# A change to a kernel

A Trainium2 kernel in raw Bass. Each change is traced through the code before it is run; then its result is given, and at the end why.

## The inputs

From the reference program:

~~~python
kernel_name = 'mk_gps_d1_gnn_r32_85af66'
~~~

The reference program's inputs, by name, type and shape:

~~~text
x: float32 [3125, 256]
src: int32 [50000]
dst: int32 [50000]
L0_gnn_W1: float32 [256, 128]
L0_gnn_b1: float32 [128]
L0_gnn_W2: float32 [128, 256]
L0_gnn_b2: float32 [256]
L0_mix_t: float32 [4]
L0_mix_w_qkv: float32 [256, 384]
L0_mix_mem_kv: float32 [2, 4, 32, 4]
L0_mix_w_out: float32 [128, 256]
L0_mix_b_out: float32 [256]
L0_mix_g_out: float32 [256]
L0_mix_g_pre: float32 [256]
L0_ffn_router_w: float32 [8, 256]
L0_ffn_w1: float32 [8, 256, 256]
L0_ffn_b1: float32 [8, 256]
L0_ffn_w2: float32 [8, 256, 256]
L0_ffn_b2: float32 [8, 256]
~~~

## The kernel

This version passes the check below. Parts that the changes do not touch are left out, as marked.

~~~python
from contextlib import ExitStack
import concourse.bass as bass
from concourse import mybir
ALU = mybir.AluOpType
ACT = mybir.ActivationFunctionType
AX = mybir.AxisListType
F32 = mybir.dt.float32
BF16 = mybir.dt.bfloat16
F16 = mybir.dt.float16
F32R = mybir.dt.float32r
I32 = mybir.dt.int32
P = 128
NODES, DIM, HID, EDGES = 3125, 256, 128, 50000
HEADS, HEAD_DIM, MEM = 4, 32, 4
EXPERTS = 8
W = 5
PT = 125
C = 5
SLOTS = C * W
WINDOWS = NODES // W
# ... lines 21 to 23 left out
STEPS = 1024
CH = STEPS // P
KEYS = SLOTS * W
NO_NODE = 4000
NO_KEY = 1000.0
UNIT = 8
GROUP = 4
UNITS = P // UNIT
PAIR = 2
BUFFERS = 2
SPILLED = CH - BUFFERS
SECOND_ORDER = [*range(SPILLED, CH), *range(SPILLED)]
# ... lines 36 to 48 stand in the diff
    def __init__(self, eng, sem):
        self.eng, self.sem, self.n, self.base = eng, sem, 0, 0
    def did(self, ins):
        ins.then_inc(self.sem, 1)
        self.n += 1
    def wait(self):
        self.eng.wait_ge(self.sem, self.base + self.n)
    def enter(self, i, per):
        self.start, self.per, self.base = self.n, per, i * per
    def leave(self, count):
        assert self.n - self.start == self.per, (self.n - self.start, self.per)
        self.n, self.base = self.start + count * self.per, 0
def gps_layer(nc, x, src, dst, gnn_w1, gnn_b1, gnn_w2, gnn_b2, w_qkv, mem_kv, w_out, b_out, g_out,
              g_pre, router_w, moe_w1, moe_b1, moe_w2, moe_b2, out):
    ctx = ExitStack()
    with ctx:
        def sb(name, shape, dt, scope=ctx):
            return scope.enter_context(nc.sbuf_tensor(name, shape, dt))
        def sem(name):
            return ctx.enter_context(nc.semaphore(name))
        psA, psB, psC, psD = (ctx.enter_context(nc.psum_tensor(f"ps{n}", [P, 1024], F32)) for n in "ABCD")
# ... lines 70 to 75 left out
        acc = sb("acc", [P, SLOTS, DIM], F32)
# ... lines 77 to 100 left out
        with ExitStack() as st:
            used = 0
            def early(name, shape, dt):
                nonlocal used
                size = {F32: 4, I32: 4, F16: 2, BF16: 2}[dt]
# ... lines 106 to 109 left out
            def up_to(offset, name):
                nonlocal used
                assert used <= offset, (name, used, offset)
# ... lines 113 to 121 left out
            prev_dst = early("prev_dst", [P, TCH], I32)
            prev_w = early("prev_w", [P, TCH], I32)
# ... lines 124 to 161 left out
            e_dst = early("e_dst", [P, TCH, P], I32)
            e_src = early("e_src", [P, TCH, P], I32)
            dst_w = early("dst_w", [P, TCH, P], I32)
            src_w = early("src_w", [P, TCH, P], I32)
            src_c = early("src_c", [P, TCH, P], I32)
# ... lines 167 to 170 left out
            xn = early("xn", [P, SLOTS, DIM], F32)
            up_to(COUNTS_AT + 2 * COUNTS_BYTES, "qkv")
            qkv = early("qkv", [P, SLOTS, QKV + 1], F32)
            mix = qkv[:, :, HID:QKV]
        with ExitStack() as st:
            part2 = sb("part2", [P, 2, CH, W * HID], F16, st)
            post = sb("post", [P, W * HID], F32, st)
            aggT = sb("aggT", [P, W, P], F32, st)
            experts_from = st.pop_all()
            hs2 = sb("hs2", [P, SLOTS, 2, HID], F16, st)
            hot = sb("hot", [P, 2, UNIT // PAIR, 2, P, PAIR], BF16, st)
            sum_both = sb("sum_both", [P, 2, 2 * HID], F32, st)
# ... lines 183 to 189 stand in the diff
            sb("before_b2", [P, HS2_BYTES], mybir.dt.uint8, st)
            b2_rows = sb("b2_rows", [P, EXPERTS, DIM], F32, st)
            sb("before_w1", [P, COUNTS_AT - SUMS_BYTES - HS2_BYTES - EXPERTS * DIM * 4], mybir.dt.uint8, st)
            with ExitStack() as late:
                with ExitStack() as raw:
                    w1_raw = sb("w1_raw", [P, EXPERTS, 2, DIM], F32, raw)
                w1_split = sb("w1_split", [P, 2, EXPERTS, 2, DIM], F32R, late)
                with ExitStack() as tokens:
                    rows = sb("rows", [P, C, W, ROW], F32, tokens)
                    tokT = sb("tokT", [P, 2, W * PT], F32, tokens)
# ... lines 200 to 207 stand in the diff
                w2_raw = sb("w2_raw", [P, EXPERTS, 2, DIM], F32, raw)
            w2_lo = sb("w2_lo", [P, EXPERTS, 2, DIM], F32R, st)
            w2_hi = sb("w2_hi", [P, EXPERTS, 2, DIM], F32R, st)
            row_of = sb("row_of", [P, SLOTS], F32, st)
            before = sb("before", [P, P], BF16, st)
            all_ones = sb("all_ones", [P, P], BF16, st)
            member = sb("member", [P, W, EXPERTS], BF16, st)
            members = sb("members", [P, EXPERTS], F32, st)
            passed = sb("passed", [P, EXPERTS], BF16, st)
            region_at = sb("region_at", [P, EXPERTS], F32, st)
            logit = sb("logit", [P, W, EXPERTS], F32, st)
            top = sb("top", [P, W, 8], F32, st)
# ... lines 220 to 223 left out
            pick = sb("pick", [P, 2, W, EXPERTS], F32, st)
            picked = sb("picked", [P, 2, W, EXPERTS], F32, st)
            place_of = sb("place_of", [P, W, EXPERTS], F32, st)
            place_f = sb("place_f", [P, 2, W], F32, st)
            place = sb("place", [P, 2, SLOTS], I32, st)
            upto = sb("upto", [1, EXPERTS, EXPERTS], F32, st)
            tiles_f = sb("tiles_f", [1, EXPERTS], F32, st)
            tiles_i = sb("tiles_i", [1, EXPERTS], I32, st)
            tiles_n = sb("tiles_n", [1, EXPERTS], F32, st)
            tiles_sq = sb("tiles_sq", [1, EXPERTS, EXPERTS], F32, st)
            tiles_end = sb("tiles_end", [1, EXPERTS], F32, st)
            past_e = sb("past_e", [1, MOE_TILES, EXPERTS], F32, st)
            past_n = sb("past_n", [1, MOE_TILES, EXPERTS], F32, st)
            tile_e = sb("tile_e", [1, MOE_TILES], F32, st)
            tile_n = sb("tile_n", [1, MOE_TILES], F32, st)
# ... lines 239 to 254 stand in the diff
        in_x = sem("in_x")
        in_w = sem("in_w")
        in_w1, in_w2 = sem("in_w1"), sem("in_w2")
        vector_done = sem("vector_done")
        scalar_done = sem("scalar_done")
        ident_ok = sem("ident_ok")
        q_ready = sem("q_ready")
        q_spread = sem("q_spread")
        q_used = sem("q_used")
        window_node_hot_ok = sem("window_node_hot_ok")
        sel_ok = sem("sel_ok")
        step_degree_in = sem("step_degree_in")
# ... lines 267 to 323 left out
        weights_in_row = sem("weights_in_row")
# ... lines 325 to 328 left out
        spread = sem("spread")
        tok_transposed = sem("tok_transposed")
        slots_in = [sem(f"slots_in{b}") for b in range(X_BUFS)]
        slots_transposed = sem("slots_transposed")
        slots_high_ok = sem("slots_high_ok")
        slots_low_ok = sem("slots_low_ok")
        in_b2 = sem("in_b2")
        b2_added = sem("b2_added")
        w1_now_ok = sem("w1_now_ok")
        gate_row_ok = sem("gate_row_ok")
        gate_ok = sem("gate_ok")
# ... lines 340 to 350 stand in the diff
        hs_high_ok = sem("hs_high_ok")
        hs_low_ok = sem("hs_low_ok")
        max_ok = sem("max_ok")
        max_in = sem("max_in")
        pow_ok = sem("pow_ok")
        pow_in = sem("pow_in")
        scale_ok = sem("scale_ok")
        second_sums_ok = sem("second_sums_ok")
        second_in = sem("second_in")
        second_ok = sem("second_ok")
        stored = sem("stored")
# ... lines 362 to 364 left out
        TOKEN_PARTS = ((0, 0, W, psA[:, 0:W * P]), (1, 0, 3, psA[:, W * P:8 * P]), (1, 3, W, psC[:, DIM:2 * DIM]))
        LOGITS, RANKS, TOTAL = psC[0:PT, 512:512 + W * EXPERTS], psC[0:PT, 576:576 + W * EXPERTS], psC[0:1, 640:640 + EXPERTS]
        NODE_ORDER = (4, 0, 1, 2, 3)
        def w2_out(d):
            return psB[0:PT, DIM * d:DIM * d + DIM] if d < 4 else psC[0:PT, 0:DIM]
        x_v = x.rearrange("(c p m) f -> p c (m f)", p=PT, m=W)
        acc_v = acc[:, :, :].rearrange("p (c m) f -> p c (m f)", m=W)
        def sum_bank(g, d):
            return (psB[:, 0:512], psB[:, 512:1024], psC[:, 0:512])[g][:, 2 * HID * (d % 2):2 * HID * (d % 2) + 2 * HID]
        def sum_part(part, k, g):
            return part2[:, part, k, 2 * HID * g:2 * HID * g + HID * len(SUM_GROUPS[g])]
        def sum_parts(g):
            return (psB[:, 0:512], psB[:, 512:1024], psC[:, 0:2 * HID])[g].rearrange("p (d q f) -> p d q f", q=2, f=HID)
# ... lines 378 to 380 left out
        def _(sp):
# ... lines 382 to 384 left out
            sp.wait_ge(pads, 3)
            for e_sb, e in ((e_dst, dst), (e_src, src)):
                sp.dma_start(e_sb[:, 0:TCH - 1, :], e[0:full * P].rearrange("(c p e) -> p c e", p=P, e=P)).then_inc(in_edges, 16)
                sp.dma_start(e_sb[0:n_last, TCH - 1, :], e[full * P:(full + n_last) * P].rearrange("(p e) -> p e", e=P)).then_inc(in_edges, 16)
                sp.dma_start(e_sb[n_last:n_last + 1, TCH - 1, 0:tail], e[(full + n_last) * P:EDGES].rearrange("(p e) -> p e", p=1)).then_inc(in_edges, 16)
            ends = dst[0:(EDGES // P) * P].rearrange("(t e) -> t e", e=P)[:, P - 1:P]
            sp.dma_start(prev_dst[1:P, 0:1], ends[0:P - 1, :], allow_slow_non_contiguous=True).then_inc(in_edges, 16)
            for c in range(1, TCH):
                k = P if c < TCH - 1 else TLAST
                sp.dma_start(prev_dst[0:k, c:c + 1], ends[c * P - 1:c * P - 1 + k, :],
                             allow_slow_non_contiguous=True).then_inc(in_edges, 16)
            for lo, hi in ((0, 112), (112, PT)):
                sp.dma_start(acc_v[lo:hi], x_v[lo:hi]).then_inc(in_x, 16)
            loads = [
# ... lines 399 to 404 left out
                (b1_all[:, :], gnn_b1.rearrange("(a f) -> a f", a=1).to_broadcast([P, HID])),
                (b2_all[:, :], gnn_b2.rearrange("(a f) -> a f", a=1).to_broadcast([P, DIM])),
                (bout_all[:, :], b_out.rearrange("(a f) -> a f", a=1).to_broadcast([P, DIM])),
                (gout_all[:, :], g_out.rearrange("(a f) -> a f", a=1).to_broadcast([P, DIM])),
# ... lines 409 to 413 left out
            for to, frm in loads:
                sp.dma_start(to, frm).then_inc(in_w, 16)
            assert len(loads) == 14
            sp.wait_ge(zeros_ok, 1)
            sp.wait_ge(in_x, 32)
            for e in range(EXPERTS + 1):
                size = REGION if e < EXPERTS else SLOT
                run = 136
                sp.dma_start(slots[REGION * e:REGION * e + size, :].rearrange("(p s) f -> p (s f)", p=P).rearrange("p (a b) -> p a b", b=run),
                             zeros[:, 0:run].unsqueeze(1).to_broadcast([P, size * ROW // P // run, run])).then_inc(zeroed, 16)
            for k in range(SPILLED):
                if k == 1:
                    sp.wait_ge(acc_mixed, C)
                    sp.dma_start(w2_raw[:, :, :, :].rearrange("p e k f -> p (e k) f"), moe_w2.rearrange("e (k p) f -> p (e k) f", p=P)).then_inc(in_w2, 16)
                sp.wait_ge(counts_ok, UNITS * (k + 1))
                sp.dma_start(kept[k], counts[:, k % BUFFERS].rearrange("p s j -> p (s j)")).then_inc(kept_ok[k], 16)
            for k in range(SPILLED):
                sp.wait_ge(kept_ok[k], 16)
                sp.wait_ge(summed, SG * (CH + k + 1))
                sp.dma_start(counts[:, (SPILLED + k) % BUFFERS].rearrange("p s j -> p (s j)"),
                             kept[k]).then_inc(back_ok[k], 16)
            sp.wait_ge(summed, SG * (2 * CH - 1))
# ... lines 436 to 441 stand in the diff
                at = sp.value_load(tab_r[0:1, n:n + 1], min_val=0, max_val=EXPERTS * REGION)
                if n >= X_BUFS:
                    sp.wait_ge(slots_transposed, n - X_BUFS + 1)
# ... lines 445 to 462 stand in the diff
        def _(pool):
            pool.memset(e_dst[:, TCH - 1, :], NO_NODE).then_inc(pads, 1)
            pool.memset(e_src[:, TCH - 1, :], 0).then_inc(pads, 1)
            pool.memset(prev_dst[:, :], 0).then_inc(pads, 1)
            pool.memset(zeros[:, :], 0).then_inc(zeros_ok, 1)
            kw = dict(allow_small_or_imprecise_dtypes=True)
            pool.iota(t_of[:, :], [[P, TCH]], base=0, channel_multiplier=1, **kw).then_inc(consts, 1)
            pool.iota(iota_s[:, :], [[1, STEPS]], base=0, channel_multiplier=0, **kw).then_inc(consts, 1)
            pool.iota(t_of16[:, :], [[P, TCH]], base=0, channel_multiplier=1, **kw).then_inc(consts, 1)
            pool.iota(s_of[:, :], [[P, CH]], base=0, channel_multiplier=1, **kw).then_inc(consts, 1)
            pool.iota(ident_row[:, :], [[1, P]], base=0, channel_multiplier=0, **kw).then_inc(consts, 1)
            pool.iota(ident_col[:, :], [[0, 1]], base=0, channel_multiplier=1, **kw).then_inc(consts, 1)
            pool.iota(iota_j[:, :, :], [[1, P], [0, PAIR]], base=0, channel_multiplier=0, **kw).then_inc(consts, 1)
            pool.memset(ones16[:, :], 1.0).then_inc(consts, 1)
# ... lines 477 to 482 stand in the diff
                pool.wait_ge(place_ok, c + 1)
                for d in range(W):
                    for j in range(2):
# ... lines 486 to 497 stand in the diff
        @block.vector
        def _(v):
            st = Steps(v, vector_done)
            v.wait_ge(in_edges, IN_EDGES)
            v.wait_ge(consts, CONSTS)
            st.did(v.tensor_scalar(dst_w[:], e_dst[:], 1.0 / W, -0.4, ALU.mult, ALU.add))
            st.did(v.tensor_scalar(src_w[:], e_src[:], 1.0 / W, -0.4, ALU.mult, ALU.add))
            st.did(v.tensor_scalar(prev_w[:], prev_dst[:], 1.0 / W, -0.4, ALU.mult, ALU.add))
            v.tensor_scalar(ident[:], ident_row[:], ident_col[:], None, ALU.is_equal).then_inc(ident_ok, 1)
            st.did(v.tensor_scalar(diag[:], ident_row[:], ident_col[:], 1.0 / P, ALU.is_equal, ALU.mult))
            st.wait()
            st.did(v.scalar_tensor_tensor(q_r[:], dst_w[:], -float(W), e_dst[:], ALU.mult, ALU.add))
            st.did(v.tensor_tensor(q_wt[:], dst_w[:], t_of[:, :].unsqueeze(2).to_broadcast([P, TCH, P]), ALU.add))
            st.did(v.scalar_tensor_tensor(src_d[:], src_w[:], -float(W), e_src[:], ALU.mult, ALU.add))
# ... lines 512 to 515 left out
            st.did(v.scalar_tensor_tensor(q_b[:], src_c[:], -float(PT), src_w[:], ALU.mult, ALU.add))
            st.did(v.scalar_tensor_tensor(src_slot[:], src_c[:], float(W), src_d[:], ALU.mult, ALU.add))
# ... lines 518 to 520 left out
            st.did(v.scalar_tensor_tensor(q_key[:], src_slot[:], float(W), q_r[:], ALU.mult, ALU.add))
# ... lines 522 to 524 left out
            v.nop().then_inc(q_ready, 1)
            v.wait_ge(in_x, 32)
            for n in range(SLOTS):
                st.did(v.bn_stats(stats[0:PT, n, :], acc[0:PT, n, :]))
            v.wait_ge(q_spread, 1)
            v.tensor_tensor(outside[:], psA[:], iota_s[:], ALU.not_equal).then_inc(q_used, 1)
# ... lines 531 to 534 left out
            v.scalar_tensor_tensor(key, outside[:].rearrange("p (g s) -> p g s", s=PAIR), NO_KEY,
                                   psC[:].rearrange("p (g s) -> p g s", s=PAIR), ALU.mult, ALU.add).then_inc(q_used, 1)
            v.wait_ge(q_spread, 4)
            v.tensor_copy(brow, psD[:].rearrange("p (g s) -> p g s", s=PAIR)).then_inc(q_used, 1)
# ... lines 539 to 549 left out
            for n in range(SLOTS):
                v.tensor_scalar(xn[0:PT, n, :], acc[0:PT, n, :], mv[0:PT, n, 0:1], rstd[0:PT, n:n + 1],
# ... lines 552 to 562 left out
            for d in range(W):
                v.tensor_scalar(r_hot[:, d, :], r_in[:], float(d), None, ALU.is_equal).then_inc(window_node_hot_ok, 1)
# ... lines 565 to 575 left out
            def hot_unit(slot, column):
                pairs = UNIT // PAIR
                val = places[:, column // PAIR:column // PAIR + pairs].rearrange("p g w s -> p (g w) s")
                v.tensor_tensor(hot[:, slot].rearrange("p g w n s -> p (g w) n s"), iota_j[:, :, :].unsqueeze(1).to_broadcast([P, 2 * pairs, P, PAIR]),
                                val.unsqueeze(2).to_broadcast([P, 2 * pairs, P, PAIR]), ALU.is_equal).then_inc(hot_ready, 1)
            qv = qkv[0:PT, :, 0:HID].rearrange("p n (h d) -> p n h d", h=HEADS)
            qr = qred[0:PT, :].rearrange("p (n h) -> p n h", h=HEADS)
            def q_block(c):
                sl = slice(W * c, W * c + W)
                return qv[:, sl], qr[:, sl], qr[:, sl].unsqueeze(3).to_broadcast([PT, W, HEADS, HEAD_DIM])
# ... lines 586 to 593 left out
            def block_done(c):
# ... lines 595 to 597 left out
                v.tensor_tensor(h, h, dinv[0:PT, W * c:W * c + W].unsqueeze(2).to_broadcast([PT, W, HID]), ALU.mult).then_inc(hs_ok, 1)
# ... lines 599 to 604 left out
            def add_xn(c):
                a = acc[0:PT, W * c:W * c + W, :]
                v.tensor_tensor(a, a, xn[0:PT, W * c:W * c + W, :], ALU.add).then_inc(xn_free, 1)
            def add_b2(c):
                a = acc[0:PT, W * c:W * c + W, :]
                v.wait_ge(xn_free, c + 1)
                v.tensor_tensor(a, a, b2_all[0:PT, :].unsqueeze(1).to_broadcast([PT, W, DIM]), ALU.add).then_inc(acc_xn_ok, 1)
            def add_mix(c):
# ... lines 613 to 618 left out
                a = acc[0:PT, W * c:W * c + W, :]
# ... lines 620 to 651 left out
            def make_scale(layer):
                st.did(v.tensor_reduce(hs_max[0:PT, 0:1], hs_max[0:PT, 1:C + 1], AX.X, ALU.max))
                st.wait()
                v.nop().then_inc(max_ok, 1)
                v.wait_ge(max_in, layer + 1)
                st.did(v.tensor_reduce(top_hs[:, 0:1], psD[0:1, 768:768 + PT], AX.X, ALU.max))
# ... lines 658 to 660 left out
                bits = top_hs[:, :].bitcast(I32)
                st.did(v.tensor_scalar(bits[:, 1:2], bits[:, 0:1], 0xFF << 23, None, ALU.bitwise_and))
                st.wait()
                st.did(v.tensor_scalar(bits[:, 2:3], bits[:, 1:2], -1.0, float((2 * 127 + 14) << 23), ALU.mult, ALU.add))
                st.did(v.tensor_scalar(bits[:, 3:4], bits[:, 1:2], float((14 - 7) << 23), None, ALU.subtract))
                st.wait()
                v.nop().then_inc(pow_ok, 1)
                v.wait_ge(pow_in, layer + 1)
                st.did(v.tensor_copy(scale[:, :], psD[:, 896:898]))
                st.wait()
                v.nop().then_inc(scale_ok, 1)
            def hs_low(c, n):
                v.wait_ge(hs_high_ok, n + 1)
                v.scalar_tensor_tensor(hs2[0:PT, bass.ds(W * c, W), 1, :], hs[0:PT, bass.ds(W * c, W), :], scale[0:PT, 0:1],
                                       hs2[0:PT, bass.ds(W * c, W), 0, :], ALU.mult, ALU.subtract).then_inc(hs_low_ok, 1)
            v.wait_ge(attention_pe, 2)
            kv_ = qkv[0:PT, :, HID:2 * HID]
            for c in range(C):
                kc = kv_[:, W * c:W * c + W, :]
                v.tensor_tensor(kc, kc, psA[0:PT, 256:256 + HID].unsqueeze(1).to_broadcast([PT, W, HID]), ALU.subtract).then_inc(k_sub, 1)
            v.nop().then_inc(attention_dve, 1)
# ... lines 682 to 704 left out
            v.tensor_copy(wr[:], psD[:, 0:2 * EXPERTS].rearrange("p (k e) -> p k e", k=2)).then_inc(router_ok, 1)
            v.tensor_copy(eb1[:], psD[:, 128:128 + 2 * EXPERTS]).then_inc(router_ok, 1)
            v.wait_ge(attention_pe, 5)
            v.tensor_copy(wmix[:], psB[:, 256:256 + DIM]).then_inc(attention_dve, 1)
            for g, (n0, tiles) in enumerate(TILE_GROUPS):
                v.wait_ge(attended, g + 1)
                v.tensor_tensor(mix[0:PT, n0:n0 + tiles, :], (psC, psB)[g % 2][0:PT, 0:DIM * tiles].rearrange("p (t f) -> p t f", f=DIM),
                                bout_all[0:PT, :].unsqueeze(1).to_broadcast([PT, tiles, DIM]), ALU.add).then_inc(attended_ok, 1)
# ... lines 713 to 716 left out
            v.nop().then_inc(merge_used, 1)
            v.nop().then_inc(hs_ok, 1)
# ... lines 719 to 731 left out
            for layer in range(2):
# ... lines 733 to 766 left out
                if layer == 0:
                    for c in range(C):
                        v.wait_ge(hs_ok, c + (C + 1))
                        dv = dinv[0:PT, W * c:W * c + W].unsqueeze(2).to_broadcast([PT, W, HID])
                        v.wait_ge(merged, c + 1)
                        v.scalar_tensor_tensor(post_v, (psD, psA)[c % 2][0:PT, 0:W * HID].rearrange("p (d f) -> p d f", d=W), scale[0:PT, 1:2],
                                               hs[0:PT, W * c:W * c + W, :], ALU.mult, ALU.add).then_inc(merge_used, 1)
                        v.wait_ge(merge_used, c + 2)
                        st.did(v.tensor_tensor(post_v, post_v, dv, ALU.mult))
                        st.wait()
                        st.did(v.tensor_tensor(post_v, post_v, b1_all[0:PT, :].unsqueeze(1).to_broadcast([PT, W, HID]), ALU.add))
                        st.wait()
                        v.scalar_tensor_tensor(hs[0:PT, bass.ds(W * c, W), :], post_v, 0.0, dv, ALU.max, ALU.mult).then_inc(hs_ok, 1)
                        v.wait_ge(hs_ok, c + (C + 2))
                        st.did(v.tensor_reduce(hs_max[0:PT, bass.ds(c + 1, 1)], hs[0:PT, bass.ds(W * c, W), :].rearrange("p d f -> p (d f)"),
                                               AX.X, ALU.max))
                    st.wait()
                    make_scale(1)
# ... lines 785 to 791 stand in the diff
            st.did(v.memset(passed[:], 0.0))
            st.did(v.tensor_tensor(upto[:], ident_row[0:1, 0:EXPERTS].unsqueeze(1).to_broadcast([1, EXPERTS, EXPERTS]),
                                   ident_row[0:1, 0:EXPERTS].unsqueeze(2).to_broadcast([1, EXPERTS, EXPERTS]), ALU.is_le))
            v.wait_ge(w_hi_ok, 2)
            v.tensor_tensor(w1_split[:, 0], w1_raw[:], w1_split[:, 1].bitcast(F32), ALU.subtract).then_inc(w_lo_ok, 1)
            st.wait()
            def router(c):
                v.wait_ge(logit_in, c + 1)
                st.did(v.tensor_copy(logit[0:PT], LOGITS.rearrange("p (n e) -> p n e", e=EXPERTS)))
                st.wait()
                for d in range(W):
# ... lines 803 to 807 left out
                st.wait()
                for j in range(2):
                    st.did(v.tensor_tensor(pick[0:PT, j], ident_row[0:PT, 0:EXPERTS].unsqueeze(1).to_broadcast([PT, W, EXPERTS]),
                                           topi[0:PT, :, j:j + 1].to_broadcast([PT, W, EXPERTS]), ALU.is_equal))
                st.wait()
                v.tensor_tensor(member[0:PT], pick[0:PT, 0], pick[0:PT, 1], ALU.add).then_inc(member_ok, 1)
                v.wait_ge(prob_exp, c + 1)
                st.did(v.tensor_scalar(gap[0:PT], odds[0:PT], 1.0, None, ALU.add))
                st.wait()
                st.did(v.reciprocal(share[0:PT, 0], gap[0:PT]))
                st.wait()
# ... lines 819 to 826 stand in the diff
                v.wait_ge(rank_in, c + 1)
                st.did(v.tensor_tensor(place_of[0:PT], RANKS.rearrange("p (n e) -> p n e", e=EXPERTS),
                                       region_at[0:PT].unsqueeze(1).to_broadcast([PT, W, EXPERTS]), ALU.add))
                st.did(v.tensor_reduce(members[0:PT], member[0:PT].rearrange("p n e -> p e n"), AX.X, ALU.add))
                st.wait()
                v.tensor_tensor(passed[0:PT], passed[0:PT], members[0:PT], ALU.add).then_inc(members_ok, 1)
                st.did(v.tensor_tensor(picked[0:PT], pick[0:PT], place_of[0:PT].unsqueeze(1).to_broadcast([PT, 2, W, EXPERTS]), ALU.mult))
                st.wait()
                st.did(v.tensor_reduce(place_f[0:PT], picked[0:PT], AX.X, ALU.add))
                st.wait()
                v.tensor_copy(place[0:PT, :, W * c:W * c + W], place_f[0:PT]).then_inc(place_ok, 1)
            st.wait()
            for c in range(C):
                a = acc[0:PT, W * c:W * c + W, :]
                tok = rows[0:PT, c]
# ... lines 842 to 863 left out
                v.tensor_tensor(a, a, tok[:, :, 0:DIM], ALU.add).then_inc(acc_tok_ok, 1)
# ... lines 865 to 875 left out
            st.did(v.tensor_tensor(tiles_sq[:], upto[:], tiles_n[:, :].unsqueeze(1).to_broadcast([1, EXPERTS, EXPERTS]), ALU.mult))
# ... lines 877 to 879 left out
            st.did(v.tensor_tensor(past_e[:], tiles_end[:, :].unsqueeze(1).to_broadcast([1, MOE_TILES, EXPERTS]),
                                   ident_row[0:1, 0:MOE_TILES].unsqueeze(2).to_broadcast([1, MOE_TILES, EXPERTS]), ALU.is_le))
            st.wait()
            st.did(v.tensor_reduce(tile_e[:], past_e[:], AX.X, ALU.add))
            st.did(v.tensor_tensor(past_n[:], past_e[:], tiles_n[:, :].unsqueeze(1).to_broadcast([1, MOE_TILES, EXPERTS]), ALU.mult))
            st.wait()
            v.tensor_scalar(tab_e[:], tile_e[:], EXPERTS - 1.0, None, ALU.min).then_inc(table_ok, 1)
            st.did(v.tensor_reduce(tile_n[:], past_n[:], AX.X, ALU.add))
            st.wait()
            st.did(v.tensor_tensor(tile_n[:], ident_row[0:1, 0:MOE_TILES], tile_n[:], ALU.subtract))
            st.did(v.tensor_scalar(tile_at_r[:], tile_e[:], float(REGION), None, ALU.mult))
            st.wait()
# ... lines 892 to 897 stand in the diff
                    n = t + 2
                    v.wait_ge(slots_high_ok, n + 1)
                    if n >= 2:
                        v.wait_ge(upped, 2 * n - 2)
                    v.tensor_tensor(xT_lo[:, n % 2], psA[:, 512 * (n % 2):512 * (n % 2) + 512].rearrange("p (k s) -> p k s", k=2),
# ... lines 903 to 912 stand in the diff
                    v.wait_ge(hidden_high_ok, n + 1)
                    v.tensor_tensor(h_lo[:, n % 2], g_sb[:, n % 2], h_hi[:, n % 2].bitcast(F32), ALU.subtract).then_inc(hidden_low_ok, 1)
                if t >= 0:
                    v.wait_ge(gate_ok, t + 1)
                    if t == 0:
# ... lines 918 to 937 stand in the diff
            for q, ps in ((q_wt, psA), (q_r, psB), (q_key, psC), (q_b, psD)):
                for half in range(2):
                    for c in range(TCH):
                        k = P if c < TCH - 1 else TLAST
                        m = pe.matmul(ps[:, 512 * half:512 * half + 512], q[0:k, c, :], tile_at[0:k, c, 512 * half:512 * half + 512],
                                      start=(c == 0), stop=(c == TCH - 1))
                m.then_inc(q_spread, 1)
            pe.wait_ge(q_used, 1)
            for k in range(CH):
                for c in range(TCH):
                    n = P if c < TCH - 1 else TLAST
# ... lines 949 to 972 left out
            def project(n):
# ... lines 974 to 979 left out
                for k in range(2):
                    m = pe.matmul(psC[0:PT, 512 * (n % 2):512 * (n % 2) + 512], xnT[:, n % 2, k, :], wcat[:, k, :], start=(k == 0), stop=(k == 1))
# ... lines 982 to 994 left out
            for n in range(SLOTS):
# ... lines 996 to 1000 left out
                if n >= FIRST:
                    for j in range(2):
                        g = 2 * (n - FIRST) + j
                        build(g, j, (n - FIRST) % 2, (psA, psD)[(n - FIRST) % 2])
            def spread_scale(layer):
                pe.wait_ge(max_ok, layer + 1)
                pe.transpose(psD[0:1, 768:768 + PT], hs_max[0:PT, 0:1], ident[0:PT, 0:PT]).then_inc(max_in, 1)
                pe.wait_ge(pow_ok, layer + 1)
                pe.matmul(psD[:, 896:898], ones_row[:, :], top_hs[:, 2:4], start=True, stop=True).then_inc(pow_in, 1)
# ... lines 1010 to 1030 left out
            def q_transposes(g):
# ... lines 1032 to 1034 left out
                for t in range(tiles):
                    m = pe.transpose(psD[:, 512 * (g % 2) + PT * t:512 * (g % 2) + PT * t + PT], qkv[0:PT, n0 + t, 0:HID], ident[0:PT, 0:PT])
                m.then_inc(q_transposed, 1)
            for k in range(2):
                pe.transpose(psD[:, EXPERTS * k:EXPERTS * k + EXPERTS], rw_nat[:, P * k:P * k + P], ident[0:EXPERTS, 0:EXPERTS])
            pe.transpose(psD[:, 128:128 + 2 * EXPERTS], eb1_nat[:], ident[0:2 * EXPERTS, 0:2 * EXPERTS]).then_inc(router_in, 1)
# ... lines 1041 to 1044 left out
            for g, (n0, tiles) in enumerate(TILE_GROUPS):
# ... lines 1046 to 1050 left out
                for t in range(tiles):
                    m = pe.matmul((psC, psB)[g % 2][0:PT, DIM * t:DIM * t + DIM], qT[:, g % 2, PT * t:PT * t + PT], wmix[:], start=True, stop=True)
                m.then_inc(attended, 1)
            SUM_LIST = [(g, a, d) for g, ds in enumerate(SUM_GROUPS) for a in range(SLOTS) for d in ds]
            def add_sum(buf, i, nth):
                g, a, d = SUM_LIST[i]
                first, last = d == SUM_GROUPS[g][0], d == SUM_GROUPS[g][-1]
# ... lines 1058 to 1063 left out
                if a == SLOTS - 1 and last:
                    m.then_inc(summed, 1)
            def merge(c, used, ps=psD):
                pe.wait_ge(merge_used, used)
                for lo, hi in ((0, 512), (512, W * HID)):
                    for k in range(CH):
                        for part in range(2):
                            m = pe.matmul(ps[0:PT, lo:hi], sel[:, k, bass.ds(PT * c, PT)], part2[:, part, k, lo:hi],
                                          start=(k == 0 and part == 0), stop=(k == CH - 1 and part == 1))
                m.then_inc(merged, 1)
            pe.wait_ge(consts, 9)
            pe.nop().then_inc(second_in, 1)
            pe.wait_ge(attended_ok, len(TILE_GROUPS))
            for layer in range(2):
                if layer == 0:
                    for k in range(CH):
                        pe.wait_ge(counts_ok, UNITS * (k + 1))
                        due = 0
                        for j in range(2 * UNITS if k < CH - 1 else 0):
                            g = 2 * UNITS * (k + 1) + j
                            build(g, j, j // 2 % 2, (psA, psD)[j // 2 % 2])
# ... lines 1085 to 1091 left out
                    for c in range(C):
                        merge(c, max(c, 1), (psD, psA)[c % 2])
# ... lines 1094 to 1101 left out
            def merge_transposed(c):
                if c:
                    pe.wait_ge(second_sums_ok, 2 * c)
                for d in range(W):
                    o = psD[:, PT * d:PT * d + PT] if d < 4 else psD[:, 512:512 + PT]
# ... lines 1107 to 1124 left out
            def token_transposes(c):
# ... lines 1126 to 1128 left out
                for j in range(2 * W):
                    if j == 8:
                        pe.wait_ge(second_ok, W * min(c + 1, C - 1) + 1)
                    o = psA[:, P * j:P * j + PT] if j < 8 else psC[:, DIM + P * (j - 8):DIM + P * (j - 8) + PT]
                    m = pe.transpose(o, rows[0:PT, c, j % W, P * (j // W):P * (j // W) + P], ident[0:PT, 0:PT])
# ... lines 1134 to 1143 left out
            def ranks(c):
                pe.wait_ge(member_ok, c + 1)
                pe.matmul(RANKS, before[0:PT, 0:PT], member[0:PT, :, :].rearrange("p n e -> p (n e)"), start=True, stop=False, skip_group_check=True)
                if c:
                    pe.wait_ge(members_ok, c)
                    pe.matmul(RANKS.rearrange("p (n e) -> p n e", e=EXPERTS), all_ones[0:PT, 0:PT], passed[0:PT, :].unsqueeze(1).to_broadcast([PT, W, EXPERTS]),
                              start=False, stop=False, skip_group_check=True)
                for d in range(W - 1):
                    m = pe.matmul(RANKS[:, EXPERTS * (d + 1):].rearrange("p (n e) -> p n e", e=EXPERTS), all_ones[0:PT, 0:PT],
                                  member[0:PT, d:d + 1, :].to_broadcast([PT, W - 1 - d, EXPERTS]), start=False, stop=d == W - 2, skip_group_check=True)
# ... lines 1154 to 1173 left out
            def expert_of(n):
                return pe.value_load(tab_e[0:1, n:n + 1], min_val=0, max_val=EXPERTS - 1)
            for t in range(-2, MOE_TILES):
                if t + 2 < MOE_TILES:
                    n = t + 2
                    pe.wait_ge(slots_in[n % X_BUFS], 16 * (n // X_BUFS + 1))
                    if n >= 2:
                        pe.wait_ge(slots_low_ok, n - 1)
                    for q in range(2):
                        for k in range(2):
                            at = 512 * (n % 2) + SLOT * k + P * q
                            m = pe.transpose(psA[:, at:at + P], xs[:, n % X_BUFS, q, P * k:P * k + P], ident[:, :])
                    m.then_inc(slots_transposed, 1)
                if 0 <= t + 1 < MOE_TILES:
# ... lines 1188 to 1199 left out
                if t >= 0:
                    e = expert_of(t)
                    pe.wait_ge(hidden_low_ok, t + 1)
                    if t >= 2:
                        pe.wait_ge(y_ok, 2 * t - 2)
                    for q in range(2):
                        o = (psC, psD)[q][:, 512 * (t % 2):512 * (t % 2) + DIM]
                        for i, (a, b) in enumerate(THREE):
                            for k in range(2):
                                m = pe.matmul(o, (h_hi, h_lo)[a][:, t % 2, k, P * q:P * q + P],
                                              (w2_hi, w2_lo)[b][:, bass.ds(e, 1), k, :].rearrange("p a f -> p (a f)"), start=(i == 0 and k == 0), stop=(i == 2 and k == 1))
                        m.then_inc(down, 1)
        @block.scalar
        def _(act):
# ... lines 1214 to 1227 left out
            def take_counts(unit):
# ... lines 1229 to 1233 left out
                act.copy(counts[:, k % BUFFERS, UNIT * u:UNIT * u + UNIT, :].rearrange("p (h s) j -> p h (s j)", h=2),
                         (psA, psD)[unit % 2][:, :].rearrange("p (h x) -> p h x", h=2)[:, :, 0:GROUP * KEYS]).then_inc(counts_ok, 1)
            xn_copy(0)
            for n in range(SLOTS):
# ... lines 1238 to 1240 left out
                act.copy(hs[0:PT, n, :], psC[0:PT, 512 * (n % 2):512 * (n % 2) + HID]).then_inc(projected_h_ok, 1)
                act.activation(qkv[0:PT, n, 0:QKV], psC[0:PT, 512 * (n % 2) + HID:512 * (n % 2) + 512], ACT.Copy,
# ... lines 1243 to 1257 left out
            def hs_high(layer):
                act.wait_ge(scale_ok, layer + 1)
                with act.Fori(0, C) as c:
                    act.activation(hs2[0:PT, bass.ds(W * c, W), 0, :], hs[0:PT, bass.ds(W * c, W), :], ACT.Copy, scale=scale[0:PT, 0:1]).then_inc(hs_high_ok, 1)
# ... lines 1262 to 1267 left out
            for g, (n0, tiles) in enumerate(TILE_GROUPS):
# ... lines 1269 to 1271 left out
                act.copy(qT[:, g % 2, 0:PT * tiles], psD[:, 512 * (g % 2):512 * (g % 2) + PT * tiles]).then_inc(q_transposed_ok, 1)
# ... lines 1273 to 1305 left out
            def agg_copy(c):
                act.wait_ge(merged, C + c + 1)
                act.wait_ge(second_in, c + 1)
                act.copy(aggT[:, 0:4, 0:PT], psD[:, 0:4 * PT].rearrange("p (d q) -> p d q", d=4)).then_inc(second_sums_ok, 1)
                act.copy(aggT[:, 4, 0:PT], psD[:, 512:512 + PT]).then_inc(second_sums_ok, 1)
# ... lines 1311 to 1342 left out
            for t in range(-2, MOE_TILES):
                if t + 2 < MOE_TILES:
# ... lines 1345 to 1349 left out
                    e = act.value_load(tab_e[0:1, n:n + 1], min_val=0, max_val=EXPERTS - 1)
                    act.copy(w1_now[:, n % 2], w1_split[:, :, bass.ds(e, 1), :, :].rearrange("p s a k f -> p s (a k) f")).then_inc(w1_now_ok, 1)
                    sa.did(act.copy(bias_now[:, n % 2, :], eb1[:, bass.ds(2 * e, 2)]))
                    sa.wait()
                if 0 <= t + 1 < MOE_TILES:
# ... lines 1355 to 1366 left out
_OUTS = [((NODES, DIM), 'float32')]
def kernel(**inputs):
# ... lines 1369 to 1374 left out
    for name in _INS:
        a = _np.ascontiguousarray(inputs[name])
        arrays[f"in_{name}_dram"] = a
        args.append(nc.dram_tensor(f"in_{name}_dram", a.shape, _mybir.dt.from_np(a.dtype), kind="ExternalInput").ap())
    for i, (shape, dtype) in enumerate(_OUTS):
        dt = _mybir.dt.from_np(_np.dtype(dtype))
        args.append(nc.dram_tensor(f"out_{i}_dram", shape, dt, kind="ExternalOutput").ap())
# ... lines 1382 to 1385 left out
~~~

## The check

Each version is built for the chip and then run in the instruction-level simulator with its race detector on. The run must end, and the outputs must be finite and agree with the reference within bounds. A version can fail by a data race, a semaphore race, a deadlock, NaN or inf, wrong values, a read of memory that it has not written, or a refusal by the build. The simulator fills memory that was never written with NaN and refuses most reads of bytes that still belong to an earlier tile. The race detector takes semaphore waits and drains, with what follows from them, as order. Queue order serves between TensorE's matmuls and transposes, except in the row-tile case below; on another engine it does not order a compute instruction's write after an earlier compute instruction's read, whatever the distance. It also counts as data races, when nothing orders them, two engines on one PSUM bank and 32-partition quadrant, reads included; two matmuls from different row tiles of one tiling mode into one bank and quadrant; and two Pool instructions in which different Q7 cores both read or both write the same 16 partitions, the cores being counted from each operand's start partition. A wait on an engine's compute instruction covers its earlier compute instructions. Most reads of SBUF or PSUM bytes last written under another tensor's name are refused, padding included.

## Change 1, to the kernel above

~~~diff
--- before.py
+++ after.py
@@ -36,13 +36,14 @@
 SUM_GROUPS = ((0, 1), (2, 3), (4,))
 SG = len(SUM_GROUPS)
 QKV = 3 * HID
-ROW = DIM + 2 * EXPERTS
+ROW = DIM + EXPERTS + 8
 SLOT = 256
 REGION = -(-NODES // SLOT) * SLOT
 MOE_TILES = (2 * NODES + EXPERTS * (SLOT - 1)) // SLOT
 X_BUFS = 4
-SKIP = 8191
-assert SKIP >= 2 * NODES
+SKIP = 4095
+assert SKIP >= NODES
+Y_BUFS = 3
 assert EDGE_TILES + WINDOWS - 1 <= STEPS and SLOTS * PT == NODES
 TILE_GROUPS = [(n, min(4, SLOTS - n)) for n in range(0, SLOTS, 4)]
 class Steps:
@@ -183,7 +184,6 @@
             counts = sb("counts", [P, BUFFERS, P, KEYS], F16, st)
             counts5 = counts[:, :, :, :].rearrange("p r s (a d) -> p r a d s", d=W)
         slots = nc.dram_tensor("expert_slots", [EXPERTS * REGION + SLOT, ROW], F32).ap()
-        expert_out = nc.dram_tensor("expert_out", [2 * NODES, DIM], F32).ap()
         kept = nc.dram_tensor("kept_counts", [SPILLED, P, P * KEYS], F16).ap()
         W_BYTES = EXPERTS * 2 * DIM * 4
         with ExitStack() as st:
@@ -200,8 +200,6 @@
                 xs = sb("xs", [P, X_BUFS, 2, ROW], F32, late)
                 w1_now = sb("w1_now", [P, 2, 2, 2, DIM], F32R, late)
                 xT_lo = sb("xT_lo", [P, 2, 2, SLOT], F32R, late)
-            with ExitStack() as last:
-                back = sb("back", [P, C, 2, W * DIM], F32, last)
             LATE = 2 * W_BYTES + C * W * ROW * 4 + 2 * W * PT * 4
             sb("before_w2", [P, LATE], mybir.dt.uint8, st)
             with ExitStack() as raw:
@@ -239,16 +237,20 @@
             tile_at_r = sb("tile_at_r", [1, MOE_TILES], F32, st)
             tab_e = sb("tab_e", [1, MOE_TILES], I32, st)
             tab_r = sb("tab_r", [1, MOE_TILES], I32, st)
+            other_e = sb("other_e", [1, 2, MOE_TILES], F32, st)
+            landed_f = sb("landed_f", [1, -(-MOE_TILES // Y_BUFS) * Y_BUFS], F32, st)
+            tab_landed = sb("tab_landed", [1, 2, MOE_TILES], I32, st)
+            no_row = sb("no_row", [P, 1], I32, st)
             bias_now = sb("bias_now", [P, 2, 2], F32, st)
             gate = sb("gate", [P, 2, 2], F32, st)
-            to_row = sb("to_row", [P, 3, 2], I32, st)
+            to_row = sb("to_row", [P, Y_BUFS, 2], I32, st)
         experts_from.close()
         with ExitStack() as st:
             xT_hi = sb("xT_hi", [P, 2, 2, SLOT], F32R, st)
             g_sb = sb("g_sb", [P, 2, 2, SLOT], F32, st)
             h_hi = sb("h_hi", [P, 2, 2, SLOT], F32R, st)
             h_lo = sb("h_lo", [P, 2, 2, SLOT], F32R, st)
-            y = sb("y", [P, 3, 2, DIM], F32, st)
+            y = sb("y", [P, Y_BUFS, 2, DIM], F32, st)
         pads = sem("pads")
         consts = sem("consts")
         in_edges = sem("in_edges")
@@ -340,11 +342,10 @@
         upped = sem("upped")
         down = sem("down")
         y_ok = sem("y_ok")
-        returned = [sem(f"returned{b}") for b in range(3)]
-        back_in = [sem(f"back_in{c}") for c in range(C)]
-        out_ready = sem("out_ready")
+        added = [sem(f"added{b}") for b in range(Y_BUFS)]
+        no_row_ok = sem("no_row_ok")
+        tab_landed_ok = sem("tab_landed_ok")
         acc_tok_ok = sem("acc_tok_ok")
-        first_back_ok = sem("first_back_ok")
         merged = sem("merged")
         merge_used = sem("merge_used")
         hs_ok = sem("hs_ok")
@@ -436,6 +437,11 @@
             sp.dma_start(w1_raw[:, :, :, :].rearrange("p e k f -> p (e k) f"), moe_w1.rearrange("e (k p) f -> p (e k) f", p=P)).then_inc(in_w1, 16)
             sp.dma_start(b2_rows[:, :, :].rearrange("p e f -> p (e f)"),
                          moe_b2.rearrange("(a e) f -> a (e f)", a=1).to_broadcast([P, EXPERTS * DIM])).then_inc(in_b2, 16)
+            out_v = out.rearrange("(c p m) f -> p c (m f)", p=PT, m=W)
+            for c in range(C):
+                sp.wait_ge(acc_tok_ok, c + 1)
+                for lo, hi in ((0, 112), (112, PT)):
+                    sp.dma_start(out_v[lo:hi, c], acc_v[lo:hi, c]).then_inc(stored, 16)
             sp.wait_ge(table_ok, 2)
             sp.wait_ge(spread, 16 * 2 * SLOTS)
             for n in range(MOE_TILES):
@@ -445,18 +451,8 @@
                     sp.wait_ge(gate_ok, n - X_BUFS + 1)
                     sp.wait_ge(gate_row_ok, n - X_BUFS + 1)
                 sp.dma_start(xs[:, n % X_BUFS], slots[bass.ds(at, SLOT), :].rearrange("(p q) f -> p q f", q=2)).then_inc(slots_in[n % X_BUFS], 16)
-            for b in range(3):
-                sp.wait_ge(returned[b], 32 * ((MOE_TILES - b + 2) // 3))
-            back_v = expert_out.rearrange("(j c p m) f -> p c j (m f)", j=2, p=PT, m=W)
-            out_v = out.rearrange("(c p m) f -> p c (m f)", p=PT, m=W)
-            for c in range(C):
-                for lo, hi in ((0, 112), (112, PT)):
-                    sp.dma_start(back[lo:hi, c], back_v[lo:hi, c]).then_inc(back_in[c], 16)
-            for c in range(C):
-                sp.wait_ge(out_ready, c + 1)
-                for lo, hi in ((0, 112), (112, PT)):
-                    sp.dma_start(out_v[lo:hi, c], acc_v[lo:hi, c]).then_inc(stored, 16)
-            sp.wait_ge(stored, 32 * C)
+            for b in range(Y_BUFS):
+                sp.wait_ge(added[b], 16 + 32 * len(range(b, MOE_TILES, Y_BUFS)))
         IN_W = 16 * 14
         IN_EDGES = 16 * 10
         @block.gpsimd
@@ -477,6 +473,8 @@
             pool.memset(ones_row[:, :], 1.0).then_inc(consts, 1)
             pool.wait_ge(summed, SG * 2 * CH)
             pool.iota(row_of[:, :].rearrange("p (c m) -> p c m", m=W), [[PT * W, C], [1, W]], base=-SKIP, channel_multiplier=W, **kw).then_inc(consts, 1)
+            pool.iota(landed_f[:, :].rearrange("p (a b) -> p a b", b=Y_BUFS), [[32, -(-MOE_TILES // Y_BUFS)], [0, Y_BUFS]], base=0, channel_multiplier=0, **kw).then_inc(consts, 1)
+            pool.memset(no_row[:, :], SKIP).then_inc(no_row_ok, 1)
             pool.wait_ge(zeroed, 16 * (EXPERTS + 1))
             for c in range(C):
                 pool.wait_ge(weights_in_row, 2 * c + 2)
@@ -486,12 +484,21 @@
                         n = W * c + d
                         pool.indirect_dma_start(slots[:, :], bass.IndirectOffsetOnAxis(place[0:PT, j, n:n + 1], 0), rows[0:PT, c, d, :],
                                                 None).then_inc(spread, 16)
+            pool.wait_ge(no_row_ok, 1)
+            pool.wait_ge(stored, 32 * C)
+            for b in range(Y_BUFS):
+                pool.indirect_dma_start(out[:, :], bass.IndirectOffsetOnAxis(no_row[0:PT, 0:1], 0), rows[0:PT, 0, 0, 0:DIM], None,
+                                        bounds_check=NODES - 1, oob_is_err=False, compute_op=ALU.add).then_inc(added[b], 16)
+            pool.wait_ge(tab_landed_ok, 2)
             for t in range(MOE_TILES):
+                for back in range(1, min(t, Y_BUFS - 1) + 1):
+                    landed = pool.value_load(tab_landed[0:1, back - 1, t:t + 1], min_val=16, max_val=16 + 32 * MOE_TILES)
+                    pool.wait_ge(added[(t - back) % Y_BUFS], landed)
                 pool.wait_ge(gate_row_ok, t + 1)
                 for q in range(2):
                     pool.wait_ge(y_ok, 2 * t + q + 1)
-                    pool.indirect_dma_start(expert_out[:, :], bass.IndirectOffsetOnAxis(to_row[:, t % 3, q:q + 1], 0), y[:, t % 3, q, :], None,
-                                            bounds_check=2 * NODES - 1, oob_is_err=False).then_inc(returned[t % 3], 16)
+                    pool.indirect_dma_start(out[:, :], bass.IndirectOffsetOnAxis(to_row[:, t % Y_BUFS, q:q + 1], 0), y[:, t % Y_BUFS, q, :], None,
+                                            bounds_check=NODES - 1, oob_is_err=False, compute_op=ALU.add).then_inc(added[t % Y_BUFS], 16)
         CONSTS = 9
         FIRST = 9
         assert FIRST + P // UNIT == SLOTS
@@ -785,7 +792,7 @@
                     st.did(v.tensor_scalar(second_scale[0:PT, :], dinv[0:PT, :], scale[0:PT, 1:2], None, ALU.mult))
                     with v.Fori(0, C) as c:
                         hs_low(c, c + C)
-            v.wait_ge(consts, CONSTS + 1)
+            v.wait_ge(consts, CONSTS + 2)
             st.did(v.tensor_scalar(before[:], ident_row[:], ident_col[:], None, ALU.is_gt))
             st.did(v.tensor_scalar(all_ones[:], ident_row[:], 0.0, 1.0, ALU.mult, ALU.add))
             st.did(v.tensor_scalar(region_at[:], ident_row[:, 0:EXPERTS], float(REGION), None, ALU.mult))
@@ -819,8 +826,7 @@
                 st.did(v.tensor_tensor(share[0:PT, 1], odds[0:PT], share[0:PT, 0], ALU.mult))
                 st.wait()
                 st.did(v.tensor_tensor(picked[0:PT], pick[0:PT], share[0:PT].unsqueeze(3).to_broadcast([PT, 2, W, EXPERTS]), ALU.mult))
-                v.scalar_tensor_tensor(rows[0:PT, c, :, DIM + EXPERTS:ROW], pick[0:PT, 1], float(NODES),
-                                       row_of[0:PT, W * c:W * c + W].unsqueeze(2).to_broadcast([PT, W, EXPERTS]), ALU.mult, ALU.add).then_inc(weights_in_row, 1)
+                v.tensor_copy(rows[0:PT, c, :, DIM + EXPERTS:ROW], row_of[0:PT, W * c:W * c + W].unsqueeze(2).to_broadcast([PT, W, ROW - DIM - EXPERTS])).then_inc(weights_in_row, 1)
                 st.wait()
                 v.tensor_tensor(rows[0:PT, c, :, DIM:DIM + EXPERTS], picked[0:PT, 0], picked[0:PT, 1], ALU.add).then_inc(weights_in_row, 1)
             def slot_places(c):
@@ -892,6 +898,17 @@
             st.did(v.scalar_tensor_tensor(tile_at_r[:], tile_n[:], float(SLOT), tile_at_r[:], ALU.mult, ALU.add))
             st.wait()
             v.tensor_scalar(tab_r[:], tile_at_r[:], float(EXPERTS * REGION), None, ALU.min).then_inc(table_ok, 1)
+            st.did(v.memset(other_e[:], 1.0))
+            st.wait()
+            for back in range(1, Y_BUFS):
+                st.did(v.tensor_tensor(other_e[:, back - 1, back:MOE_TILES], tile_e[:, back:MOE_TILES], tile_e[:, 0:MOE_TILES - back], ALU.not_equal))
+            st.wait()
+            for back in range(1, Y_BUFS):
+                st.did(v.tensor_scalar(other_e[:, back - 1, :], other_e[:, back - 1, :], 32.0, None, ALU.mult))
+            st.wait()
+            for back in range(1, Y_BUFS):
+                v.scalar_tensor_tensor(tab_landed[:, back - 1, back:MOE_TILES], landed_f[:, 0:MOE_TILES - back], 16.0, other_e[:, back - 1, back:MOE_TILES],
+                                       ALU.add, ALU.add).then_inc(tab_landed_ok, 1)
             v.wait_ge(table_ok, 2)
             for t in range(-2, MOE_TILES):
                 if t + 2 < MOE_TILES:
@@ -903,10 +920,9 @@
                                     xT_hi[:, n % 2].bitcast(F32), ALU.subtract).then_inc(slots_low_ok, 1)
                 if t >= 0:
                     e = v.value_load(tab_e[0:1, t:t + 1], min_val=0, max_val=EXPERTS - 1)
-                    if t >= 3:
-                        v.wait_ge(returned[t % 3], 32 * (t // 3))
-                    v.tensor_scalar(to_row[:, t % 3, :], xs[:, t % X_BUFS, :, bass.ds(e + (DIM + EXPERTS), 1)].rearrange("p q a -> p (q a)"), float(SKIP), None,
-                                    ALU.add).then_inc(gate_row_ok, 1)
+                    if t >= Y_BUFS:
+                        v.wait_ge(added[t % Y_BUFS], 16 + 32 * (t // Y_BUFS))
+                    v.tensor_scalar(to_row[:, t % Y_BUFS, :], xs[:, t % X_BUFS, :, DIM + EXPERTS], float(SKIP), None, ALU.add).then_inc(gate_row_ok, 1)
                     v.tensor_copy(gate[:, t % 2, :], xs[:, t % X_BUFS, :, bass.ds(DIM + e, 1)].rearrange("p q a -> p (q a)")).then_inc(gate_ok, 1)
                 if 0 <= t + 1 < MOE_TILES:
                     n = t + 1
@@ -918,20 +934,11 @@
                         v.wait_ge(in_b2, 16)
                     for q in range(2):
                         v.wait_ge(down, 2 * t + q + 1)
-                        v.tensor_tensor(y[:, t % 3, q, :], (psC, psD)[q][:, 512 * (t % 2):512 * (t % 2) + DIM],
+                        v.tensor_tensor(y[:, t % Y_BUFS, q, :], (psC, psD)[q][:, 512 * (t % 2):512 * (t % 2) + DIM],
                                         b2_rows[:, bass.ds(e, 1), :].rearrange("p a f -> p (a f)"), ALU.add).then_inc(b2_added, 1)
                     for q in range(2):
                         v.wait_ge(b2_added, 2 * t + q + 1)
-                        v.tensor_scalar(y[:, t % 3, q, :], y[:, t % 3, q, :], gate[:, t % 2, q:q + 1], None, ALU.mult).then_inc(y_ok, 1)
-            for c in range(C):
-                a = acc_v[0:PT, c]
-                v.wait_ge(acc_tok_ok, c + 1)
-                v.wait_ge(back_in[c], 32)
-                v.tensor_tensor(a, a, back[0:PT, c, 0], ALU.add).then_inc(first_back_ok, 1)
-            for c in range(C):
-                a = acc_v[0:PT, c]
-                v.wait_ge(first_back_ok, c + 1)
-                v.tensor_tensor(a, a, back[0:PT, c, 1], ALU.add).then_inc(out_ready, 1)
+                        v.tensor_scalar(y[:, t % Y_BUFS, q, :], y[:, t % Y_BUFS, q, :], gate[:, t % 2, q:q + 1], None, ALU.mult).then_inc(y_ok, 1)
         @block.tensor
         def _(pe):
             pe.wait_ge(q_ready, 1)
~~~

### Trace

1. Hunks in order.
 - Constants: `ROW = DIM + EXPERTS + 8`, `SKIP = 4095`, `Y_BUFS = 3`.
 - DRAM `expert_out` and SBUF `back` are dropped.
 - New `other_e`, `landed_f`, `tab_landed`, `no_row`; `to_row` and `y` are sized by `Y_BUFS`.
 - Semaphores `added[3]`, `no_row_ok` and `tab_landed_ok` replace `returned`, `back_in`, `out_ready` and `first_back_ok`.
 - SP stores `acc` to `out` before the tile loop, and waits `added` at the end.
 - Pool: an iota into `landed_f`, a memset of `no_row`, three initial indirect accumulates from `rows`, then accumulating scatters of `y` into `out`.
 - Vector: `consts` wait raised by one, a row number copied into `rows`, the `tab_landed` table, a new `to_row` source, the tail adds removed.

2. Constants. `ROW` = 256 + 8 + 8 = 272, the same as 256 + 16. `rows` is 25 * 272 * 4 = 27,200 bytes per partition. `MOE_TILES` = (6250 + 2040) // 256 = 32. `SKIP` = 4095 exceeds `NODES - 1` = 3124. A padding slot holds 0, so `to_row` gives 4095, which is out of bounds and skipped. A real row stores node - 4095 and comes back as the node. The broadcast in `tensor_copy` has width `ROW - DIM - EXPERTS` = 8 and fits. Indices close.

3. New tables. `landed_f` has 11 * 3 = 33 cells and the pattern `[[32, 11], [0, 3]]`, giving 32 * (n // 3). It increments nothing but `consts`: nine, then `row_of` 10, `landed_f` 11. The vector wait `CONSTS + 2` = 11 covers both. `no_row` has its own semaphore, waited before use. `tab_landed[.., back-1, 0:back]` is never written; is it read? Pool reads with `range(1, min(t, Y_BUFS - 1) + 1)`, so t >= back always. The question closes there.

4. Table values. For t=1, back=1: same expert gives 16 + 0; another expert gives 16 + 32 = 48, meaning tile 0 fully landed. For t=4, back=1 (tile 3, slot 0): 16 + 32 = 48 when equal, 80 when different. For t=31, back=2 (tile 29, slot 2, 29 // 3 = 9): 304 or 336. The maximum allowed 16 + 32 * 32 = 1040 is not reached. Tile t-3 is covered by the vector wait `16 + 32 * (t // 3)` before `to_row`, passed to Pool through `gate_row_ok`.

5. Are additions into one row of `out` lost? The Trainium skill's DMA page warns that an accumulate beside another access of the same bytes must wait for the earlier DMA's semaphore. Two scatters of one tile, or of neighbouring tiles of one expert, touch distinct nodes, since `pick` names two different experts per token. Tiles of different experts wait for 48-style totals. The initial stores are covered by `pool.wait_ge(stored, 32 * C)`. This closes for the real tiles.

6. SP order. `sp.wait_ge(acc_tok_ok, c + 1)` stands after the loads of `w1_raw` and `b2_rows`, so the vector work for `acc_tok_ok` appears to need nothing from later SP lines; part of that loop is left out. Pool then waits `stored` 160, which SP issues without needing Pool's tile loop. `spread` comes from Pool lines before the `stored` wait. No cycle shows. `acc` is not written again by printed lines after `acc_tok_ok`, since the two tail adds are removed. The final wait is 16 + 32 * len: lengths 11, 11, 10 give 368, 368, 336, exactly the increments made.

7. The initial accumulates read `rows[0:PT, 0, 0, 0:DIM]`. Do those bytes still belong to `rows` then? The layout: `rows` and `tokT` are opened in `tokens`, inside `with ExitStack() as tokens:`. That scope closes, and `xs = sb("xs", [P, X_BUFS, 2, ROW], F32, late)` is the next allocation. `LATE` counts `w1_split`, then `rows`, then `tokT`, which agrees that `rows` follows `w1_split` directly. So `xs` starts at the address where `rows` started. `xs` buffer 0 covers 2 * 272 * 4 = 2176 bytes; the new read covers bytes 0 to 1023 of the same range, on partitions 0 to 124.

8. Who orders that read with the load of `xs[:, 0]`? SP's load for n=0 waits `table_ok` 2 and `spread` 16 * 2 * SLOTS = 800. The 50 spread scatters account for all 800. The three new DMAs increment `added[b]`, not `spread`. For n=0 the `slots_transposed`, `gate_ok` and `gate_row_ok` waits apply only when `n >= X_BUFS`. SP waits on `added` only after the loop.

9. Is there an order the other way? Pool waits `no_row_ok` and `stored` before the initial DMAs. `stored` is raised by SP's output stores, issued before the `xs` load, so it does not imply the load happened or did not. A common start with `spread` fails as well: Pool issues the initial DMAs without waiting on `spread`, and the DMA page of the Trainium skill says that DMAs on one queue are not ordered by completion, and nothing orders DMAs across the engines. The read of `rows` and the write of `xs[:, 0]` are therefore concurrent in both directions.

10. Can the skip of every row make it harmless? `no_row` holds 4095 everywhere, so nothing should be written to `out`. The source operand is still named over 125 partitions of 256 floats. Whether a wholly skipped scatter still counts its source is not stated; the instruction's declared read remains. If the load lands first, the read would instead meet bytes last written under `xs`. On ordinary timing Pool issues the three DMAs right after the spreads, while SP still waits for `spread` to finish landing, so the read tends to come first and the later write meets an unordered read.

11. The `added` waits. At t=1 with one expert for tiles 0 and 1 (about 781 rows an expert, so roughly four tiles each), Pool waits `added[0]` >= 16. Outstanding on that semaphore are the initial DMA's 16 and tile 0's two 16s, with no wait between them. Any of those can bring the count to 16. That is a possible semaphore race, though the table wants nothing at that point. From t=3 the vector wait for 48 makes the lower totals certain beforehand. This place is reached only after tile 0's `y_ok`, much later than the first `xs` load.

12. Vector remainder. `y` and `to_row` slots are rewritten only after the `added` wait at t >= 3 in the same iteration. `xs[:, t % X_BUFS, :, DIM + EXPERTS]` is read before the reload, which waits `gate_row_ok`. `tab_landed` operands pass `st.wait()` between stages. These close.

13. Weighing. The first fault met is the source of the initial accumulates: `rows` shares its start with `xs`, and neither `spread`, `table_ok` nor `stored` orders the read against the load of `xs[:, 0]`. It holds on every schedule, either as an unordered pair or, if late, as a read of another tensor's bytes. The partial wait on `added` comes later. A data race is the forecast.

Verdict before the run: it fails with a data race (chance of passing: 17 in 100).

### Result

The version failed with a data race.

~~~text
RaceCondition: Single-core race (core 0)
WRITE(xs) without proper synchronization with prior op READ(rows) that updates added0 to 16, but this WRITE only waited on added0 >= 0. Both are SDMA packets (numbered per (queue, engine) ring, over the whole run, in the order their producers registered them): prior is packets on SWDGE queue 0 (qPoolDynamic) engines 10,11,12,13,14 (#50 on engine 0); current is packets on HWDGE queue of SP (qSPDynamicHW) engines 0,1,2,3,4,5,6,7,8,9,10,11,12,13,14,15 (#60 on engine 0): different DMA queues, and nothing but a waited semaphore orders packets across queues. Remedy: wait the earlier DMA's semaphore  [cut]
Prior Instruction I-861 :  PL DMACopy out=[dt.float32@out_0_dram_set:[[256, 3125], [1, 256]]] in=[dt.float32@rows_set:[[6800, 125], [1, 256]], dt.int32@no_row_set:[[1, 125], [1, 1]], R[Pool_val_3124_859]] queue=qPoolDynamic mode=Copy oob_is_err=False cce_op=AluOpType.add single_packet=False ant_dge_precooked=False  update:S[added0]+=16
Current Instruction I-155 :  SP DMACopy out=[dt.float32@xs_set:[[2176, 128], [1, 544]], R64[SP_bcreg0_lo:SP_bcreg0_hi]] in=[dt.float32@expert_slots_set:R[SP_tmp_153][[544, 128], [1, 544]], R64[SP_bcreg0_lo:SP_bcreg0_hi]] queue=qSPDynamicHW mode=Copy oob_is_err=True cce_op=AluOpType.bypass single_packet=False ant_dge_precooked=True  update:S[slots_in0]+=16
~~~

## Trying a fix

Step 8 found it: I-861 is an initial accumulate reading rows and raising added0 to 16; I-155 is SP's load into xs, raising slots_in0, which waited added0 only for 0. SP needs added[b] at 16 before its first load.

~~~diff
--- before.py
+++ after.py
@@ -445,4 +445,6 @@
             sp.wait_ge(table_ok, 2)
             sp.wait_ge(spread, 16 * 2 * SLOTS)
+            for b in range(Y_BUFS):
+                sp.wait_ge(added[b], 16)
             for n in range(MOE_TILES):
                 at = sp.value_load(tab_r[0:1, n:n + 1], min_val=0, max_val=EXPERTS * REGION)
~~~

All three reads of rows land before any xs load. Tile scatters need y_ok, hence that load, so their increments follow SP's waits, and Pool's waits for 16 also become safe. No cycle appears: the initial accumulates need stored at 160, whose stores SP issues earlier. The remaining risk is a hidden race between accumulates in out, or values resting on left-out lines; distinct nodes and the table argue against the former. Chance of passing: 86 in 100.

The patched version passed the check.

The pass confirms the new order and shows no second fault; the patched version was not run on a chip. The patch cures the fault and keeps the whole change. It gives up an overlap: the first load of `xs` now also waits for the output stores and all three initial accumulates. No run tested the three waits apart.

## Why change 1 failed

The deciding rule is in the message, and the Trainium skill's DMA page agrees: between DMAs on different queues, with no drain between them, only a waited completion semaphore gives an order. Before the change, the printed DMAs that read `rows` were the 50 scatters, and SP's wait for `spread` at 800 covered them all.

On a chip the harm looks nil: every index is 4095 against a bound of 3124 with `oob_is_err=False`, so whatever is read should be discarded, and a read cannot damage `xs` (not run).

The trace in hindsight. Steps 7 to 9 decided it. Step 10's "right after the spreads" leaves out `pool.wait_ge(no_row_ok, 1)` and `pool.wait_ge(stored, 32 * C)`, that is 160, which stand between the spreads and the three DMAs; its guess about timing is not needed for the race. Its doubt whether a skipped scatter still counts its source is settled for the checker: it does.

Step 11's doubt about partial waits on `added` was not tested in the failing version, whose run stopped at another race. By the rule it stands where tiles 0 and 1 are of one expert: tile 0's increments are ordered neither after Pool's wait for 16 nor after the initial increment that it counts. Step 11 is false in "From t=3 the vector wait for 48 makes the lower totals certain beforehand": at t=3 Pool can still wait for 16 on `added[1]` and `added[2]`, and it makes those waits before its wait for `gate_row_ok` at 4, through which that vector wait reaches it. In the patched version SP's waits put every tile's increments after the initial 16 on each of the three semaphores. An increment ordered after those that a wait counted is safe, and the pass agrees. Step 6 rested partly on left-out vector lines.

To carry over. When a change adds a DMA that reads an old buffer late, even one whose rows are all to be skipped, look up which later tensor shares those bytes and check that the first write to those bytes is ordered after the new DMA's completion, for example by a wait on its own semaphore, made by the writing engine or by one that it waits for.
